# A change to a kernel

A Trainium2 kernel in raw Bass. Each change is traced through the code before it is run; then its result is given, and at the end why.

## The inputs

From the reference program:

~~~python
kernel_name = 'mk_gnn_resnorm_d1_gnn_r64_7f7786'
~~~

The reference program's inputs, by name, type and shape:

~~~text
x: float32 [50000, 160]
src: int32 [25000]
dst: int32 [25000]
edge_attr_4: float32 [25000, 4]
node_vec1: float32 [50000, 1]
L0_gnn_wm000: float32 [64, 1, 64]
L0_gnn_wm011: float32 [64, 1, 32]
L0_gnn_wm101: float32 [32, 1, 32]
L0_gnn_wm110: float32 [32, 1, 64]
L0_gnn_lm0: float32 [64, 64]
L0_gnn_lm1: float32 [32, 32]
L0_gnn_wu000: float32 [64, 64, 64]
L0_gnn_wu011: float32 [64, 32, 32]
L0_gnn_wu101: float32 [32, 64, 32]
L0_gnn_wu110: float32 [32, 32, 64]
L0_gnn_lu0: float32 [64, 64]
L0_gnn_lu1: float32 [32, 32]
~~~

## The kernel

This version passes the check below.

~~~python
import concourse.bass as bass
from concourse import mybir
from contextlib import ExitStack
import numpy as np
N, E, F0, F1, C = 50000, 25000, 64, 32, 160
P = 128
J = 4
T = P * J
TILES = -(-E // T)
COLS = TILES * J
EP = TILES * T
NX = N + P
JN = 8
JQ = 4
TN = P * JN
NT = -(-N // TN)
NB = 4
ROWS = NT * TN
ZSTEP = 7
EPS = 1e-5
S = 8
NC = 32
NG = 20
OPS = 4
NV = OPS * S
KF = 608
FRONT_PAD = 64
def x1_at(k):
    place = np.arange(F1)
    return 8 * ((place // 8 - k) % 4) + place % 8
def chunk_u(c):
    s, i = divmod(c, 4)
    return 32 * (s // 4) + 8 * i + 2 * (s % 4) + np.arange(2)
def selectors():
    row = np.arange(128)[:, None]
    m = np.arange(128)[None, :]
    live, r, tile = row % 32 < 24, row % 8, row // 32
    parts = [live & (r == 2 * n + m // 64) for n in range(4)]
    parts += [live & (r == 4 * n + m // 32) for n in range(2)]
    parts += [live & (8 * ((tile - k) % 4) + r == m % 32) for k in range(3)]
    return np.concatenate([np.broadcast_to(a, (128, 128)) for a in parts], 1)
SEL2, SEL4, REPX, NSEL = 0, 4, 6, 9
def constants():
    p = np.arange(128)
    return {
        "c_sel": (selectors(), "bfloat16"),
        "c_eyeb": (np.eye(128), "bfloat16"),
        "c_eye": (np.eye(128), "float32"),
        "c_fold": (p[:, None] % 64 == np.arange(64)[None, :], "float32"),
        "c_sum": (np.arange(60)[None, :] == 28 + p[:, None] // 32, "float32"),
        "c_earlier": (p[None, :] < p[:, None], "float32"),
        "c_dump": (N + p[:, None], "float32"),
    }
AUX_AT = {(0, 1): ["xt"],
          (1, 0): ["sx0"], (1, 1): ["sx1"], (1, 2): ["ul0"],
          (2, 0): ["ul1"], (2, 1): ["sx2"], (2, 2): ["sx3"],
          (3, 0): ["sx4"], (3, 1): ["ud0"], (3, 2): ["ft0"],
          (4, 0): ["ud1"], (4, 1): ["a1"], (4, 2): ["ft1"],
          (5, 0): ["ft2"], (5, 1): ["a2"], (5, 2): ["ft3"],
          (6, 0): ["ft4"], (6, 1): ["a3"], (6, 2): ["a0"],
          (7, 0): ["xr0"], (7, 1): ["xr1"], (7, 2): ["xr2"]}
ORDER = [a for at in sorted(AUX_AT) for a in AUX_AT[at]]
BACK = [a for a in ORDER if a[0] == "u"]
FRONT = [a for a in ORDER if a[0] != "u"]
NAUX = len(ORDER)
NFRONT = len(FRONT)
class Pos:
    def __init__(self, before, order):
        self.before = before
        self.at = {a: n for n, a in enumerate(order)}
    def after(self, name):
        return self.before + (self.at[name] + 1)
def prologue_pos():
    return Pos(0, FRONT)
def body_pos(t, back, front):
    order = [a for a in ORDER if (back and a in BACK) or (front and a in FRONT)]
    return Pos(NFRONT if isinstance(t, int) and t == 0 else t * NAUX + (2 * NFRONT - NAUX), order)
def tail_pos():
    return Pos((TILES - 1) * NAUX + (2 * NFRONT - NAUX) + len(BACK), BACK)
def build(nc, x, xT, xQ, idx, srcT, attr, wm, w000, w110, wt, wl, c_sel, c_eyeb, c_eye, c_fold, c_sum,
          c_earlier, c_dump, out):
    f32, b16, i32 = mybir.dt.float32, mybir.dt.bfloat16, mybir.dt.int32
    ALU, ACT, AX = mybir.AluOpType, mybir.ActivationFunctionType, mybir.AxisListType
    ctx = ExitStack()
    with ctx:
        def sb(name, shape, dt=f32):
            return ctx.enter_context(nc.sbuf_tensor(name, shape, dt))
        def sem(name):
            return ctx.enter_context(nc.semaphore(name))
        acc = nc.dram_tensor("acc", (ROWS, C), f32, kind="Internal").ap()
        sel = sb("sel", [128, NSEL, 128], b16)
        eyeb = sb("eyeb", [128, 128], b16)
        eye = sb("eye", [128, 128])
        fold = sb("fold", [128, 64])
        sum4 = sb("sum4", [128, 60])
        earlier = sb("earlier", [P, P])
        dump = sb("dump", [P, 1])
        zeros = sb("zeros", [P, 1, 2 * C])
        WM = sb("WM", [128, 5, 128])
        W000 = sb("W000", [128, NC, F0])
        W110 = sb("W110", [128, S, F0])
        WT = sb("WT", [128, S, 128])
        WL = sb("WL", [128, 2, 128])
        idx_all = sb("idx_all", [P, TILES * 2 * J], i32)
        attr_all = sb("attr_all", [P, COLS * 4])
        icur = sb("icur", [P, 2 * J], i32)
        acur = sb("acur", [P, J, 4])
        G = sb("G", [P, J, C])
        XI = sb("XI", [P, J, FRONT_PAD + C])
        R = sb("R", [P, J, C])
        F = sb("F", [P, J, KF])
        SX = sb("SX", [P, J, NG, 32], b16)
        FT = sb("FT", [128, 5, T])
        ST = sb("ST", [128, 2, 5, T], b16)
        RX = sb("RX", [128, 2, 7, T])
        XT = sb("XT", [128, 2, T])
        arena = sb("arena", [128, 36, T])
        PA = arena[:, 0:8, :].rearrange("p (g i) e -> p g i e", g=2)
        PB = arena[:, 8:20, :].rearrange("p (g k) e -> p g k e", g=4)
        QB = arena[:, 20:24, :].rearrange("p (g i) e -> p g i e", g=2)
        ZZ = arena[:, 24:36, :].rearrange("p (g n) e -> p g n e", g=2)
        flat_arena = arena[:, :, :].rearrange("p n e -> p (n e)")
        U0 = sb("U0", [128, T])
        U1 = sb("U1", [96, T])
        UL = sb("UL", [P, J, C])
        rows = sb("rows", [P, J, P], i32)
        srcf = sb("srcf", [P, J])
        same = sb("same", [P, J, P])
        prior = sb("prior", [P, J, P])
        dup = sb("dup", [P, J])
        todump = sb("todump", [P, J])
        sidx = sb("sidx", [P, J], i32)
        sizes = (TN, TN // JQ, JN * C, JN * C)
        starts = [NB * sum(sizes[:n]) for n in range(4)]
        xa, xb, ya, yo = (flat_arena[:, o:o + NB * w].rearrange("p (b f) -> p b f", b=NB)
                          for o, w in zip(starts, sizes))
        tail_arena = flat_arena[:, starts[3] + NB * sizes[3]:]
        stats, mv, ve, sd, r0, hv, rs, nb = (
            tail_arena[:, o * NB * JN:(o + w) * NB * JN].rearrange("p (b j w) -> p b j w", b=NB, w=w)
            for o, w in ((0, 6), (6, 2), (8, 1), (9, 1), (10, 1), (11, 1), (12, 1), (13, 1)))
        ve, sd, r0, hv, rs, nb = (a[:, :, :, 0] for a in (ve, sd, r0, hv, rs, nb))
        psum = ctx.enter_context(nc.psum_tensor("banks", [128, 8, 512], f32))
        low, high = psum[:, 0:3, :], psum[:, 3:5, :]
        aux, acc0, acc1 = psum[:, 5, :], psum[:, 6, :], psum[:, 7, :]
        quads = [psum[:, 0:3, :], psum[:, 3:6, :]]
        tables_in, consts_in = sem("tables_in"), sem("consts_in")
        msg_weights_in, weights_in = sem("msg_weights_in"), sem("weights_in")
        zeros_made, acc_zeroed = sem("zeros_made"), sem("acc_zeroed")
        pads_made = sem("pads_made")
        msg_weights_ready, weights_ready = sem("msg_weights_ready"), sem("weights_ready")
        wl_ready = sem("wl_ready")
        idx_cur, attr_cur = sem("idx_cur"), sem("attr_cur")
        parted, parted_v = sem("parted"), sem("parted_v")
        xj_in, xi_in = sem("xj_in"), sem("xi_in")
        hx_done, rx_done, mx_done, lx_done = sem("hx_done"), sem("rx_done"), sem("mx_done"), sem("lx_done")
        feat_pool, feat_copy = sem("feat_pool"), sem("feat_copy")
        aux_ready, aux_evac = sem("aux_ready"), sem("aux_evac")
        filled, made = sem("filled"), sem("made")
        q_half, q_made = sem("q_half"), sem("q_made")
        a_used, z_used, q_used = sem("a_used"), sem("z_used"), sem("q_used")
        acc_evac = sem("acc_evac")
        rows_in = sem("rows_in")
        srcf_made, same_made, idx_step = sem("srcf_made"), sem("same_made"), sem("idx_step")
        prior_made = sem("prior_made")
        sidx_made = sem("sidx_made")
        scattered = sem("scattered")
        nx_in = [sem(f"nx_in{b}") for b in range(NB)]
        na_in = [sem(f"na_in{b}") for b in range(NB)]
        n_lin = sem("n_lin")
        n_sum = sem("n_sum")
        n_stats, n_aggr, n_mv, n_sd = sem("n_stats"), sem("n_aggr"), sem("n_mv"), sem("n_sd")
        n_step, n_rs0, n_rs = sem("n_step"), sem("n_rs0"), sem("n_rs")
        n_norm = sem("n_norm")
        n_out = [sem(f"n_out{b}") for b in range(NB)]
        NCONST = 7 * 16
        srcT_rows = srcT.rearrange("(t j) p -> t j p", j=J)
        def op_after(t, s, o):
            return t * NV + (OPS * s + o + 1)
        block = ctx.enter_context(nc.Block())
        @block.sync
        def _(sp):
            sp.dma_start(idx_all[:, :], idx).then_inc(tables_in, 16)
            sp.dma_start(attr_all[:, :], attr).then_inc(tables_in, 16)
            for d, c in ((eye[:, :], c_eye), (eyeb[:, :], c_eyeb),
                         (sel[:, :, :].rearrange("p a b -> p (a b)"), c_sel),
                         (fold[:, :], c_fold), (sum4[:, :], c_sum), (earlier[:, :], c_earlier), (dump[:, :], c_dump)):
                sp.dma_start(d, c).then_inc(consts_in, 16)
            sp.dma_start(WM[:, :, :].rearrange("p a b -> p (a b)"), wm).then_inc(msg_weights_in, 16)
            sp.dma_start(WT[:, :, :].rearrange("p a b -> p (a b)"), wt).then_inc(weights_in, 16)
            sp.dma_start(W000[:, :, :].rearrange("p a b -> p (a b)"), w000).then_inc(weights_in, 16)
            sp.dma_start(W110[:, :, :].rearrange("p a b -> p (a b)"), w110).then_inc(weights_in, 16)
            sp.dma_start(WL[:, :, :].rearrange("p a b -> p (a b)"), wl).then_inc(weights_in, 16)
            def load_rows(t, first=False):
                if not first:
                    sp.wait_ge(same_made, t)
                sp.dma_start(rows[:, :, :], srcT_rows[t, :, :].rearrange("(a j) p -> a j p", a=1)
                             .to_broadcast((P, J, P))).then_inc(rows_in, 16)
            load_rows(0, first=True)
            sp.wait_ge(zeros_made, 1)
            with sp.Fori(0, NT // ZSTEP) as i:
                sp.wait_ge(made, i * OPS + OPS)
                for n in range(ZSTEP):
                    sp.dma_start(acc[bass.ds((i * ZSTEP + n) * TN, TN), :].rearrange(
                        "(p a r) c -> p a (r c)", p=P, r=2), zeros[:, :, :].to_broadcast((P, JN // 2, 2 * C))
                        ).then_inc(acc_zeroed, 16)
            with sp.Fori(1, TILES) as t:
                load_rows(t)
            def x_loads(n, b):
                sp.dma_start(xa[:, b, :], xT[0:128, bass.ds(n * TN, TN)]).then_inc(nx_in[b], 16)
                sp.dma_start(xb[:, b, :], xQ[:, bass.ds(n * (TN // JQ), TN // JQ)]).then_inc(nx_in[b], 16)
            def first_row(n):
                return N - TN if isinstance(n, int) and n == NT - 1 else n * TN
            def acc_load(n, b):
                sp.dma_start(ya[:, b, :], acc[bass.ds(first_row(n), TN), :].rearrange("(p j) c -> p (j c)", p=P)
                             ).then_inc(na_in[b], 16)
            sp.wait_ge(a_used, TILES * 2 * S)
            sp.wait_ge(z_used, TILES * S)
            sp.wait_ge(q_used, TILES * S // 2)
            for n in range(NB):
                x_loads(n, n)
            sp.wait_ge(scattered, 16 * J * TILES)
            for n in range(NB):
                acc_load(n, n)
            def next_loads(n, b):
                sp.wait_ge(n_lin, n - (NB - 1))
                x_loads(n, b)
                sp.wait_ge(n_norm, n - (NB - 1))
                acc_load(n, b)
            with sp.Fori(1, NT // NB) as i:
                for b in range(NB):
                    next_loads(NB * i + b, b)
            for n in range(NT // NB * NB, NT):
                next_loads(n, n % NB)
            for b in range(NB):
                sp.wait_ge(n_out[b], 16 * ((NT - b + NB - 1) // NB))
        @block.gpsimd
        def _(pool):
            pool.memset(SX[:, :, :, :], 0.0).then_inc(pads_made, 1)
            pool.memset(XI[:, :, 0:FRONT_PAD], 0.0).then_inc(pads_made, 1)
            pool.wait_ge(tables_in, 32)
            def gather_start(f, pos=None):
                if pos:
                    pool.wait_ge(xi_in, f * 64)
                    pool.wait_ge(xj_in, f * 64)
                pool.tensor_copy(icur[:, :], idx_all[:, bass.ds(f * (2 * J), 2 * J)]).then_inc(idx_cur, 1)
                pool.wait_ge(idx_cur, f + 1)
                if pos:
                    pool.wait_ge(feat_pool, f * 3)
                    pool.wait_ge(feat_copy, f * 2)
                    pool.wait_ge(hx_done, f)
                    pool.wait_ge(rx_done, f)
                    pool.wait_ge(aux_evac, pos.after("xt"))
                pool.sem_inc(parted, 1)
            def gather(j):
                pool.indirect_dma_start(G[:, j, :], None, x,
                                        bass.IndirectOffsetOnAxis(ap=icur[:, j:j + 1], axis=0)).then_inc(xj_in, 16)
                pool.indirect_dma_start(XI[:, j, FRONT_PAD:FRONT_PAD + C], None, x,
                                        bass.IndirectOffsetOnAxis(ap=icur[:, J + j:J + j + 1], axis=0)).then_inc(xi_in, 16)
            def split(a, n):
                return a[:, :, :, 8 * n:8 * n + 8]
            def by_group(a):
                return a.rearrange("p j (g r) -> p j g r", r=8)
            def rest_x(f, step):
                if step == 0:
                    pool.wait_ge(hx_done, f + 1)
                    pool.tensor_tensor(by_group(R[:, :, :]), by_group(XI[:, :, FRONT_PAD:FRONT_PAD + C]), split(SX, 0),
                                       ALU.subtract).then_inc(rx_done, 1)
                else:
                    pool.wait_ge(mx_done, f + 1)
                    pool.tensor_tensor(split(SX, 2), by_group(R[:, :, :]), split(SX, 1), ALU.subtract
                                       ).then_inc(lx_done, 1)
            def features(f, pos=None):
                pool.wait_ge(xj_in, f * 64 + 64)
                pool.wait_ge(attr_cur, f + 1)
                if pos:
                    pool.wait_ge(aux_evac, pos.after("xt"))
                a4 = acur[:, :, :].rearrange("p j (a u) -> p j a u", u=1)
                xj0 = G[:, :, 0:F0].rearrange("p j (a u) -> p j a u", a=1)
                xj1 = G[:, :, F0:C].rearrange("p j (k u) -> p j k u", k=3)
                by_a = F[:, :, 0:512].rearrange("p j (a u) -> p j a u", a=4)
                pool.tensor_tensor(by_a[:, :, :, 0:F0], xj0.to_broadcast((P, J, 4, F0)),
                                   a4.to_broadcast((P, J, 4, F0)), ALU.mult).then_inc(feat_pool, 1)
                pool.tensor_tensor(by_a[:, :, 0:3, F0:F0 + F1], xj1, a4[:, :, 3:4, :].to_broadcast((P, J, 3, F1)),
                                   ALU.mult).then_inc(feat_pool, 1)
                pool.tensor_tensor(F[:, :, 512:KF].rearrange("p j (k u) -> p j k u", k=3), xj1,
                                   a4[:, :, 0:3, :].to_broadcast((P, J, 3, F1)), ALU.mult).then_inc(feat_pool, 1)
            def scatter(b, j, pos, first=False):
                pool.wait_ge(aux_evac, pos.after(f"ud{j // 2}"))
                pool.wait_ge(sidx_made, b + 1)
                pool.wait_ge(acc_zeroed, 16 * NT)
                if not (first and j == 0):
                    pool.wait_ge(scattered, b * 64 + 16 * j)
                pool.sem_inc(parted, 1)
                pool.indirect_dma_start(acc, bass.IndirectOffsetOnAxis(ap=sidx[:, j:j + 1], axis=0), UL[:, j, :], None,
                                        compute_op=ALU.add).then_inc(scattered, 16)
            def add_components(t, m, fresh):
                g = 2 * (m % 2)
                q = QB[:, m % 2, :, :]
                pool.wait_ge(made, op_after(t, 2 * m + 1, 2))
                if not (fresh and m < 2):
                    pool.wait_ge(q_used, t * (S // 2) + (m - 1))
                pool.tensor_tensor(q, PB[:, g:g + 2, 0, :], PB[:, g:g + 2, 1, :], ALU.add).then_inc(q_half, 1)
                pool.wait_ge(q_half, t * (S // 2) + (m + 1))
                pool.tensor_tensor(q, q, PB[:, g:g + 2, 2, :], ALU.add).then_inc(q_made, 1)
            def mark_prior(b):
                pool.wait_ge(same_made, b + 1)
                if not (isinstance(b, int) and b == 0):
                    pool.wait_ge(sidx_made, b)
                pool.tensor_tensor(prior[:, :, :], same[:, :, :],
                                   earlier[:, :].rearrange("p (a e) -> p a e", a=1).to_broadcast((P, J, P)),
                                   ALU.mult).then_inc(prior_made, 1)
            def body(t, back, front):
                pos = body_pos(t, back, front)
                first = isinstance(t, int) and t == 1
                f, b, fresh = t + 1, t - 1, not back
                gathers = front and not (isinstance(t, int) and t + 2 >= TILES)
                if front:
                    rest_x(f, 0)
                    rest_x(f, 1)
                if back:
                    mark_prior(b)
                add_components(t, 0, fresh)
                if front:
                    features(f, pos)
                add_components(t, 1, fresh)
                if gathers:
                    gather_start(t + 2, pos)
                    gather(0)
                if back:
                    scatter(b, 0, pos, first)
                if gathers:
                    gather(1)
                if back:
                    scatter(b, 1, pos)
                add_components(t, 2, fresh)
                if gathers:
                    gather(2)
                    gather(3)
                if back:
                    scatter(b, 2, pos)
                    scatter(b, 3, pos)
                add_components(t, 3, fresh)
            gather_start(0)
            for j in range(J):
                gather(j)
            rest_x(0, 0)
            rest_x(0, 1)
            features(0)
            gather_start(1, prologue_pos())
            for j in range(J):
                gather(j)
            pool.wait_ge(consts_in, NCONST)
            body(0, False, True)
            with pool.Fori(0, (TILES - 3) // 2) as i:
                body(2 * i + 1, True, True)
                body(2 * i + 2, True, True)
            body(TILES - 2, True, True)
            body(TILES - 1, True, False)
            mark_prior(TILES - 1)
            tail = tail_pos()
            for j in range(J):
                scatter(TILES - 1, j, tail)
        @block.scalar
        def _(act):
            copy = ACT.Copy
            def scale(done, parts):
                for ap, c in parts:
                    act.activation(ap, ap, copy, scale=c).then_inc(done, 1)
            r96 = 96.0 ** -0.5
            def scale_message_weights():
                act.wait_ge(msg_weights_in, 16)
                scale(msg_weights_ready, ((WM[0:96, 0:3, :], r96), (WM[96:128, 0:3, :], 32.0 ** -0.5),
                                          (WM[0:64, 3, :], r96), (WM[64:128, 3, :], 0.125),
                                          (WM[0:96, 4, :], (3.0 * 96.0) ** -0.5)))
            def scale_weights():
                act.wait_ge(weights_in, 16 * 4)
                scale(weights_ready, ((WT[:, :, :], 1.0 / 64), (W000[:, :, :], 5120.0 ** -0.5),
                                      (W110[:, :, :], (3.0 * 5120.0) ** -0.5), (WL[0:64, 0, :], 0.125),
                                      (WL[64:128, 0, :], 32.0 ** -0.5), (WL[:, 1, :], 32.0 ** -0.5)))
            def load_attr(f, first=False):
                if not first:
                    act.wait_ge(feat_pool, f * 3)
                act.activation(acur[:, :, :].rearrange("p j a -> p (j a)"), attr_all[:, bass.ds(f * (4 * J), 4 * J)],
                               copy).then_inc(attr_cur, 1)
            def split_x(f, step):
                whole = XI[:, :, FRONT_PAD:FRONT_PAD + C] if step == 0 else R[:, :, :]
                if step == 0:
                    act.wait_ge(xi_in, f * 64 + 64)
                else:
                    act.wait_ge(rx_done, f + 1)
                act.activation(SX[:, :, :, 8 * step:8 * step + 8], whole.rearrange("p j (g r) -> p j g r", r=8), copy
                               ).then_inc((hx_done, mx_done)[step], 1)
            def copy_features(f):
                act.wait_ge(xj_in, f * 64 + 64)
                act.activation(F[:, :, 0:384].rearrange("p j (k u) -> p j k u", k=3)[:, :, :, 96:128],
                               G[:, :, F0:C].rearrange("p j (k u) -> p j k u", k=3), copy).then_inc(feat_copy, 1)
                act.activation(F[:, :, 448:512], G[:, :, 0:F0], copy).then_inc(feat_copy, 1)
            def evac(dst, pos, name, ps):
                act.wait_ge(aux_ready, pos.after(name))
                act.activation(dst, ps, copy).then_inc(aux_evac, 1)
            def piece(name, t, par, pos, first=False):
                n = int(name[2:] or 0) if name[0] != "a" else int(name[1])
                other = 1 - par
                if name == "xt":
                    evac(XT[64:128, other, :], pos, name, aux[64:128, 0:T])
                elif name.startswith("sx"):
                    evac(ST[:, other, n, :], pos, name, aux[:, 0:T])
                elif name.startswith("ft"):
                    r = 96 if n == 4 else 128
                    evac(FT[0:r, n, :], pos, name, aux[0:r, 0:T])
                elif name.startswith("xr"):
                    evac(RX[:, other, 1 + n, :], pos, name, aux[:, 0:T])
                elif name[0] == "a":
                    evac(RX[:, other, 3 + n if n else 0, :], pos, name, aux[:, 0:T])
                else:
                    if name == "ul0" and not first:
                        act.wait_ge(scattered, (t - 1) * 64)
                    evac(UL[:, 2 * n:2 * n + 2, :], pos, name, aux[:, 0:2 * C].rearrange("p (j c) -> p j c", j=2))
            def acc_out(b):
                act.wait_ge(a_used, b * (2 * S) + 2 * S)
                act.wait_ge(z_used, b * S + S)
                act.wait_ge(q_used, b * (S // 2) + S // 2)
                act.activation(U0[:, :], acc0[:, 0:T], copy).then_inc(acc_evac, 1)
                act.activation(U1[:, :], acc1[0:96, 0:T], copy).then_inc(acc_evac, 1)
            def body(t, par, back, front):
                pos = body_pos(t, back, front)
                first = isinstance(t, int) and t == 1
                for s in range(S):
                    if front and s == 0:
                        load_attr(t + 1)
                        split_x(t + 1, 0)
                        split_x(t + 1, 1)
                    if front and s == 2:
                        copy_features(t + 1)
                    for point in range(3):
                        for name in AUX_AT.get((s, point), []):
                            if name in pos.at:
                                piece(name, t, par, pos, first)
                    if back and s == 0:
                        acc_out(t - 1)
            act.wait_ge(tables_in, 32)
            load_attr(0, first=True)
            scale_message_weights()
            scale_weights()
            act.wait_ge(pads_made, 1)
            split_x(0, 0)
            split_x(0, 1)
            copy_features(0)
            pro = prologue_pos()
            for name in FRONT:
                piece(name, 0, 1, pro)
            body(0, 0, False, True)
            with act.Fori(0, (TILES - 3) // 2) as i:
                body(2 * i + 1, 1, True, True)
                body(2 * i + 2, 0, True, True)
            body(TILES - 2, 1, True, True)
            body(TILES - 1, 0, True, False)
            tail = tail_pos()
            acc_out(TILES - 1)
            for name in BACK:
                piece(name, TILES, 1, tail)
            def node_sd(n, b):
                act.wait_ge(n_mv, n + 1)
                act.activation(sd[:, b, :], ve[:, b, :], ACT.Sqrt).then_inc(n_sd, 1)
            def node_norm(n, b, left):
                act.wait_ge(n_rs, n + 1)
                if left is not None:
                    act.wait_ge(n_out[b], left * 16)
                for j in range(JN):
                    last = act.activation(yo[:, b, j * C:(j + 1) * C], ya[:, b, j * C:(j + 1) * C], ACT.Identity,
                                          bias=nb[:, b, j:j + 1], scale=rs[:, b, j:j + 1])
                last.then_inc(n_norm, 1)
                act.wait_ge(n_norm, n + 1)
                if isinstance(n, int) and n == NT - 1:
                    act.wait_ge(n_out[(n - 1) % NB], 16 * ((n - 1) // NB + 1))
                row = N - TN if isinstance(n, int) and n == NT - 1 else n * TN
                act.dma_start(out[bass.ds(row, TN), :].rearrange("(p j) c -> p (j c)", p=P), yo[:, b, :]
                              ).then_inc(n_out[b], 16)
            node_sd(0, 0)
            for n in range(NB):
                node_sd(n + 1, (n + 1) % NB)
                node_norm(n, n, None)
            with act.Fori(1, NT // NB) as i:
                for b in range(NB):
                    node_sd(NB * i + (b + 1), (b + 1) % NB)
                    node_norm(NB * i + b, b, i)
            for n in range(NT // NB * NB, NT):
                if n + 1 < NT:
                    node_sd(n + 1, (n + 1) % NB)
                node_norm(n, n % NB, n // NB)
        @block.vector
        def _(dve):
            def repeats(b, step, first=False):
                if step == 0:
                    dve.tensor_copy(srcf[:, :], idx_all[:, bass.ds(b * (2 * J) + J, J)]).then_inc(srcf_made, 1)
                    dve.wait_ge(srcf_made, b + 1)
                    dve.wait_ge(rows_in, b * 16 + 16)
                    for j in range(J):
                        last = dve.tensor_scalar(same[:, j, :], rows[:, j, :], srcf[:, j:j + 1], None, ALU.is_equal)
                    last.then_inc(same_made, 1)
                elif step == 1:
                    dve.wait_ge(prior_made, b + 1)
                    dve.tensor_reduce(dup[:, :], prior[:, :, :], AX.X, ALU.add).then_inc(idx_step, 1)
                    dve.tensor_scalar(todump[:, :], srcf[:, :], -1.0, dump[:, 0:1], ALU.mult, ALU.add
                                      ).then_inc(idx_step, 1)
                else:
                    dve.wait_ge(idx_step, b * 3 + 2)
                    dve.scalar_tensor_tensor(todump[:, :], dup[:, :], 1.0, todump[:, :], ALU.min, ALU.mult
                                             ).then_inc(idx_step, 1)
                    dve.wait_ge(idx_step, b * 3 + 3)
                    if not first:
                        dve.wait_ge(scattered, b * 64)
                    dve.tensor_tensor(sidx[:, :], todump[:, :], srcf[:, :], ALU.add).then_inc(sidx_made, 1)
            def body(t, par, back, front):
                pos = prologue_pos() if isinstance(t, int) and t == 0 else None
                def replicated(name):
                    if pos:
                        dve.wait_ge(aux_evac, pos.after(name))
                    else:
                        former = NFRONT - 1 - FRONT.index(name)
                        if isinstance(t, int) and t == 1:
                            dve.wait_ge(aux_evac, 2 * NFRONT - former)
                        else:
                            dve.wait_ge(aux_evac, t * NAUX + (2 * NFRONT - NAUX - former))
                for s in range(S):
                    h = s % 2
                    used = back or s >= 2
                    if used:
                        dve.wait_ge(a_used, t * (2 * S) + (2 * s - 3))
                    if s == 0:
                        replicated("a0")
                    a0 = RX[:, par, 0:1, :].to_broadcast((128, 2, T))
                    dve.wait_ge(filled, op_after(t, s, 0))
                    dve.tensor_tensor(PA[:, h, 0:2, :], low[:, 0:2, 0:T], a0, ALU.mult).then_inc(made, 1)
                    if used:
                        dve.wait_ge(a_used, t * (2 * S) + (2 * s - 2))
                    dve.wait_ge(filled, op_after(t, s, 1))
                    dve.tensor_tensor(PA[:, h, 2:4, :], high[:, 0:2, 0:T], a0, ALU.mult).then_inc(made, 1)
                    if s % 2 == 0 and (back or s >= 4):
                        dve.wait_ge(q_made, t * (S // 2) + (s // 2 - 1))
                    dve.wait_ge(filled, op_after(t, s, 2))
                    dve.tensor_tensor(PB[:, s % 4, :, :], low[:, 0:3, 0:T], RX[:, par, 4:7, :], ALU.mult
                                      ).then_inc(made, 1)
                    if used:
                        dve.wait_ge(z_used, t * S + (s - 1))
                    if s == 0:
                        replicated("xr2")
                    dve.wait_ge(filled, op_after(t, s, 3))
                    dve.tensor_tensor(ZZ[:, h, :, :].rearrange("p (n k) e -> p n k e", n=2),
                                      high[:, 0:2, 0:T].rearrange("p n (k e) -> p n k e", k=1)
                                      .to_broadcast((128, 2, 3, T)),
                                      RX[:, par, 1:7, :].rearrange("p (n k) e -> p n k e", n=2), ALU.mult
                                      ).then_inc(made, 1)
                    if back and s < 3:
                        repeats(t - 1, s, isinstance(t, int) and t == 1)
            dve.memset(zeros[:, :, :], 0.0).then_inc(zeros_made, 1)
            dve.wait_ge(tables_in, 32)
            dve.wait_ge(consts_in, NCONST)
            body(0, 0, False, True)
            with dve.Fori(0, (TILES - 3) // 2) as i:
                body(2 * i + 1, 1, True, True)
                body(2 * i + 2, 0, True, True)
            body(TILES - 2, 1, True, True)
            body(TILES - 1, 0, True, False)
            for step in range(3):
                repeats(TILES - 1, step)
            dve.wait_ge(weights_ready, 6)
            for n in range(2):
                dve.scalar_tensor_tensor(WL[:, n, :], eye[:, :], 2.0, WL[:, n, :], ALU.mult, ALU.add
                                         ).then_inc(wl_ready, 1)
            def node_stats(n, b, group):
                dve.wait_ge(n_lin, n + 1)
                dve.wait_ge(na_in[b], (group + 1) * 16)
                y = ya[:, b, :].rearrange("p (j c) -> p j c", j=JN)
                lin = quads[b % 2]
                dve.tensor_tensor(y[:, :, 0:128], lin[:, 0:2, :].rearrange("p q (j c) -> p (q j) c", c=128),
                                  y[:, :, 0:128], ALU.add).then_inc(n_sum, 1)
                dve.tensor_tensor(y[:, :, 128:C], lin[:, 2, 0:JN * 32].rearrange("p (j c) -> p j c", c=32),
                                  y[:, :, 128:C], ALU.add).then_inc(n_sum, 1)
                dve.wait_ge(n_sum, n * 2 + 2)
                for j in range(JN):
                    last = dve.bn_stats(stats[:, b, j, :], ya[:, b, j * C:(j + 1) * C])
                last.then_inc(n_stats, 1)
                dve.wait_ge(n_stats, n + 1)
                dve.sem_inc(parted_v, 1)
                for j in range(JN):
                    last = dve.bn_aggr(mv[:, b, j, :], stats[:, b, j, :])
                last.then_inc(n_aggr, 1)
                dve.wait_ge(n_aggr, n + 1)
                dve.tensor_scalar(ve[:, b, :], mv[:, b, :, 1], EPS, None, ALU.add).then_inc(n_mv, 1)
            def node_scale(n, b):
                dve.wait_ge(n_sd, n + 1)
                dve.reciprocal(r0[:, b, :], sd[:, b, :]).then_inc(n_step, 1)
                dve.wait_ge(n_step, n * 4 + 1)
                dve.tensor_tensor(hv[:, b, :], r0[:, b, :], r0[:, b, :], ALU.mult).then_inc(n_step, 1)
                dve.wait_ge(n_step, n * 4 + 2)
                dve.tensor_tensor(hv[:, b, :], hv[:, b, :], ve[:, b, :], ALU.mult).then_inc(n_step, 1)
                dve.wait_ge(n_step, n * 4 + 3)
                dve.tensor_scalar(hv[:, b, :], hv[:, b, :], -0.5, 1.5, ALU.mult, ALU.add).then_inc(n_step, 1)
                dve.wait_ge(n_step, n * 4 + 4)
                dve.tensor_tensor(rs[:, b, :], r0[:, b, :], hv[:, b, :], ALU.mult).then_inc(n_rs0, 1)
                dve.wait_ge(n_rs0, n + 1)
                dve.scalar_tensor_tensor(nb[:, b, :], mv[:, b, :, 0], -1.0, rs[:, b, :], ALU.mult, ALU.mult
                                         ).then_inc(n_rs, 1)
            for n in range(NB):
                node_stats(n, n, 0)
                if n:
                    node_scale(n - 1, n - 1)
            with dve.Fori(1, NT // NB) as i:
                for b in range(NB):
                    node_stats(NB * i + b, b, i)
                    node_scale(NB * i + (b - 1), (b - 1) % NB)
            for n in range(NT // NB * NB, NT):
                node_stats(n, n % NB, n // NB)
                node_scale(n - 1, (n - 1) % NB)
            node_scale(NT - 1, (NT - 1) % NB)
        @block.tensor
        def _(pe):
            def cols(j):
                return slice(j * P, (j + 1) * P)
            def free_of(t, s, o, fresh):
                if fresh and OPS * s + o < 2:
                    return
                pe.wait_ge(made, t * NV + (OPS * s + o - 1))
            def fill_a(t, s, half, par, fresh):
                free_of(t, s, half, fresh)
                banks = (low, high)[half]
                for q in range(2):
                    i = 2 * half + q
                    r = slice(32 * i, 32 * i + 32)
                    last = pe.matmul(banks[:, q, 0:T], sel[r, SEL2 + s % 4, :], ST[r, par, s // 4, :],
                                     start=True, stop=True)
                last.then_inc(filled, 1)
            def fill_b(t, s, par, fresh):
                free_of(t, s, 2, fresh)
                for k in range(3):
                    i = (s // 2 + k) % 4
                    r = slice(32 * i, 32 * i + 32)
                    last = pe.matmul(low[:, k, 0:T], sel[r, SEL4 + s % 2, :], ST[r, par, 2 + k, :], start=True, stop=True)
                last.then_inc(filled, 1)
            def fill_z(t, s, par, fresh):
                free_of(t, s, 3, fresh)
                pe.matmul(high[:, 0, 0:T], WT[0:64, s, :], RX[0:64, par, 0, :], start=True, stop=True)
                pe.matmul(high[:, 1, 0:T], WT[64:128, s, :], XT[64:128, par, :], start=True, stop=True
                          ).then_inc(filled, 1)
            def contract_a(t, s, half):
                pe.wait_ge(made, op_after(t, s, half))
                for q in range(2):
                    i = 2 * half + q
                    last = pe.matmul(acc0[64 * q:64 * q + 64, 0:T], W000[:, 4 * s + i, :], PA[:, s % 2, i, :],
                                     start=(s == 0 and half == 0), stop=False)
                last.then_inc(a_used, 1)
            def contract_b(t, m):
                pe.wait_ge(q_made, t * (S // 2) + (m + 1))
                for q in range(2):
                    last = pe.matmul(acc0[64 * q:64 * q + 64, 0:T], W110[:, 2 * m + q, :], QB[:, m % 2, q, :],
                                     start=False, stop=(m == S // 2 - 1))
                last.then_inc(q_used, 1)
            def sums(t, s):
                pe.wait_ge(made, op_after(t, s, 3))
                for n in range(2):
                    for k in range(3):
                        last = pe.matmul(acc1[32 * k:32 * k + 32, 0:T], sum4[:, 28 - 4 * s:60 - 4 * s],
                                         ZZ[:, s % 2, 3 * n + k, :], start=(s == 0 and n == 0),
                                         stop=(s == S - 1 and n == 1))
                last.then_inc(z_used, 1)
            def piece(name, t, par, pos):
                f, b, other = t + 1, t - 1, 1 - par
                n = int(name[2:] or 0) if name[0] != "a" else int(name[1])
                if name == "xt":
                    pe.wait_ge(xi_in, f * 64 + 64)
                elif name == "sx0":
                    pe.wait_ge(lx_done, f + 1)
                elif name == "ft0":
                    pe.wait_ge(feat_pool, f * 3 + 3)
                    pe.wait_ge(feat_copy, f * 2 + 2)
                elif name == "ul0":
                    pe.wait_ge(acc_evac, b * 2 + 2)
                elif name == "ud0":
                    pe.wait_ge(same_made, b + 1)
                before = pos.before + pos.at[name]
                if not (isinstance(before, int) and before == 0):
                    pe.wait_ge(aux_evac, before)
                if name == "xt":
                    for j in range(J):
                        last = pe.transpose(aux[:, cols(j)], XI[:, j, 0:128], eye[:, :])
                elif name.startswith("sx"):
                    for j in range(J):
                        last = pe.matmul(aux[:, cols(j)], SX[:, j, 4 * n:4 * n + 4, :].rearrange("p g r -> p (g r)"),
                                         eyeb[:, :], start=True, stop=True)
                elif name.startswith("ft"):
                    w = 96 if n == 4 else 128
                    for j in range(J):
                        last = pe.transpose(aux[0:w, cols(j)], F[:, j, 128 * n:128 * n + w], eye[:, :])
                elif name.startswith("xr"):
                    last = pe.matmul(aux[:, 0:T], sel[:, REPX + n, :], ST[:, other, 2 + n, :], start=True, stop=True)
                elif name == "a0":
                    pe.matmul(aux[:, 0:T], WM[:, 3, :], FT[:, 3, :], start=True, stop=False)
                    last = pe.matmul(aux[:, 0:T], WM[0:96, 4, :], FT[0:96, 4, :], start=False, stop=True)
                elif name[0] == "a":
                    last = pe.matmul(aux[:, 0:T], WM[:, n - 1, :], FT[:, n - 1, :], start=True, stop=True)
                else:
                    for q in range(2):
                        j, o = 2 * n + q, q * C
                        if name[1] == "l":
                            pe.matmul(aux[:, o:o + F0], U0[:, cols(j)], fold[:, :], start=True, stop=True)
                            last = pe.transpose(aux[:, o + F0:o + C], U1[:, cols(j)], eye[0:96, 0:96])
                        else:
                            last = pe.matmul(aux[:, o:o + C], same[:, j, :], UL[:, j, :], start=True, stop=True)
                last.then_inc(aux_ready, 1)
            def body(t, par, back, front):
                pos = body_pos(t, back, front)
                fresh = not back
                def pieces(s, point):
                    for name in AUX_AT.get((s, point), []):
                        if name in pos.at:
                            piece(name, t, par, pos)
                for s in range(S):
                    u, v = (t, s - 1) if s else (t - 1, S - 1)
                    lagging = s > 0 or back
                    fill_a(t, s, 1, par, fresh)
                    if lagging and s != 1:
                        contract_a(u, v, 0)
                    fill_b(t, s, par, fresh)
                    pieces(s, 0)
                    fill_z(t, s, par, fresh)
                    if s == 1:
                        if back:
                            pe.wait_ge(acc_evac, t * 2)
                        contract_a(u, v, 0)
                    if lagging:
                        sums(u, v)
                    pieces(s, 1)
                    if s + 1 < S:
                        fill_a(t, s + 1, 0, par, fresh)
                    elif front:
                        fill_a(t + 1, 0, 0, 1 - par, False)
                    if lagging:
                        contract_a(u, v, 1)
                    pieces(s, 2)
                    if s % 2 == 0 and lagging:
                        contract_b(u, (s // 2 - 1) % (S // 2))
            pe.wait_ge(consts_in, NCONST)
            pe.wait_ge(pads_made, 2)
            pe.wait_ge(msg_weights_ready, 5)
            pro = prologue_pos()
            for name in FRONT:
                piece(name, -1, 1, pro)
            pe.wait_ge(weights_ready, 6)
            fill_a(0, 0, 0, 0, True)
            body(0, 0, False, True)
            with pe.Fori(0, (TILES - 3) // 2) as i:
                body(2 * i + 1, 1, True, True)
                body(2 * i + 2, 0, True, True)
            body(TILES - 2, 1, True, True)
            body(TILES - 1, 0, True, False)
            contract_a(TILES - 1, S - 1, 0)
            sums(TILES - 1, S - 1)
            contract_a(TILES - 1, S - 1, 1)
            contract_b(TILES - 1, S // 2 - 1)
            tail = tail_pos()
            for name in BACK:
                piece(name, TILES, 1, tail)
            pe.wait_ge(wl_ready, 2)
            pe.wait_ge(aux_evac, tail.after("ud1"))
            def node_lin(n, b, group, reuse):
                if reuse:
                    pe.wait_ge(n_sum, n * 2 - 2)
                pe.wait_ge(nx_in[b], (group + 1) * 32)
                lin = quads[b % 2]
                for j in range(JN):
                    pe.matmul(lin[:, j // 4, (j % 4) * 128:(j % 4 + 1) * 128], xa[:, b, j * P:(j + 1) * P], WL[:, 0, :],
                              start=True, stop=True)
                for q in range(JN // JQ):
                    last = pe.matmul(lin[:, 2, q * 128:(q + 1) * 128], xb[:, b, q * P:(q + 1) * P], WL[:, 1, :],
                                     start=True, stop=True)
                last.then_inc(n_lin, 1)
            for n in range(NB):
                node_lin(n, n, 0, n >= 2)
            with pe.Fori(1, NT // NB) as i:
                for b in range(NB):
                    node_lin(NB * i + b, b, i, True)
            for n in range(NT // NB * NB, NT):
                node_lin(n, n % NB, n // NB, True)
_INS = ["x", "xT", "xQ", "idx", "srcT", "attr", "wm", "w000", "w110", "wt", "wl",
        "c_sel", "c_eyeb", "c_eye", "c_fold", "c_sum", "c_earlier", "c_dump"]
def weight_layouts(w):
    wm000, wm011, wm101, wm110 = (np.asarray(w[n])[:, 0, :] for n in ("wm000", "wm011", "wm101", "wm110"))
    lm0, lm1, lu0, lu1 = (np.asarray(w[n]) for n in ("lm0", "lm1", "lu0", "lu1"))
    wm = np.zeros((128, 5, 128), np.float32)
    for k in range(3):
        u = x1_at(k)
        wm[:, k, :] = np.tile(np.concatenate([wm011, wm101[u], lm1[u]], 0), (1, 4))
        wm[32 * k:32 * k + 32, 4, :] = np.tile(wm110[u], (1, 2))
    wm[:, 3, :] = np.tile(np.concatenate([wm000, lm0], 0), (1, 2))
    wu000, wu011, wu101, wu110 = (np.asarray(w[n]) for n in ("wu000", "wu011", "wu101", "wu110"))
    w000 = np.stack([wu000[chunk_u(c)].reshape(128, F0) for c in range(NC)], 1)
    w110 = wu110.reshape(S, 128, F0).transpose(1, 0, 2)
    wt = np.concatenate([wu101.transpose(1, 2, 0).reshape(F0, S * 128), wu011.transpose(0, 2, 1).reshape(F0, S * 128)], 0)
    wl = np.zeros((128, 2, 128), np.float32)
    wl[0:64, 0, 0:64] = lu0
    for q in range(2):
        wl[64 + 32 * q:96 + 32 * q, 0, 64 + 32 * q:96 + 32 * q] = lu1
    for q in range(JQ):
        wl[32 * q:32 * q + 32, 1, 32 * q:32 * q + 32] = lu1
    return {"wm": wm.reshape(128, -1), "w000": w000.reshape(128, -1), "w110": w110.reshape(128, -1), "wt": wt,
            "wl": wl.reshape(128, -1)}
def kernel(x, src, dst, edge_attr_4, node_vec1, **w):
    import ml_dtypes
    import concourse.bacc as _bacc
    from concourse.bass_utils import run_bass_kernel_spmd as _run
    x = np.asarray(x)
    by_k = x[:, F0:].reshape(N, F1, 3).transpose(0, 2, 1)
    xk = np.concatenate([x[:, :F0], by_k.reshape(N, 3 * F1)], 1)
    table = np.zeros((NX, C), np.float32)
    table[:N, :F0] = x[:, :F0]
    for k in range(3):
        table[:N, F0 + F1 * k:F0 + F1 * (k + 1)] = by_k[:, k, x1_at(k)]
    tiled = np.concatenate([xk[:(NT - 1) * TN], xk[N - TN:]], 0)
    xT = tiled.reshape(NT, P, JN, C).transpose(3, 0, 2, 1).reshape(C, NT * TN)
    xQ = tiled.reshape(NT, P, JN // JQ, JQ, C)[..., 128:].transpose(3, 4, 0, 2, 1).reshape(128, NT * TN // JQ)
    def padded(a, fill):
        a = np.asarray(a)
        return np.concatenate([a, np.full((EP - E,) + a.shape[1:], fill, a.dtype)], 0)
    src_p = padded(src, NX - 1).reshape(P, TILES, 1, J)
    dst_p = padded(dst, 0).reshape(P, TILES, 1, J)
    arrays = {
        "x": table, "xT": xT[:128], "xQ": xQ,
        "idx": np.concatenate([dst_p, src_p], 2).reshape(P, TILES * 2 * J),
        "srcT": src_p.reshape(P, COLS).T, "attr": padded(edge_attr_4, 0).reshape(P, COLS * 4),
    }
    arrays |= weight_layouts({k[len("L0_gnn_"):]: v for k, v in w.items()})
    for name, (a, dt) in constants().items():
        arrays[name] = np.asarray(a, dtype=ml_dtypes.bfloat16 if dt == "bfloat16" else dt)
    arrays = {k + "_dram": np.ascontiguousarray(v) for k, v in arrays.items()}
    nc = _bacc.Bacc("TRN2", target_bir_lowering=False, num_devices=1)
    args = [nc.dram_tensor(n + "_dram", arrays[n + "_dram"].shape, mybir.dt.from_np(arrays[n + "_dram"].dtype),
                           kind="ExternalInput").ap() for n in _INS]
    out = nc.dram_tensor("out_dram", (N, C), mybir.dt.float32, kind="ExternalOutput").ap()
    build(nc, *args, out)
    got = _run(nc, [arrays], core_ids=[0]).results[0]["out_dram"]
    return np.concatenate([got[:, :F0], got[:, F0:].reshape(N, 3, F1).transpose(0, 2, 1).reshape(N, 3 * F1)], 1)
~~~

## The check

Each version is built for the chip and then run in the instruction-level simulator with its race detector on. The run must end, and the outputs must be finite and agree with the reference within bounds. A version can fail by a data race, a semaphore race, a deadlock, NaN or inf, wrong values, a read of memory that it has not written, or a refusal by the build. The simulator fills memory that was never written with NaN and refuses most reads of bytes that still belong to an earlier tile.

## Change 1, to the kernel above

~~~diff
--- before.py
+++ after.py
@@ -52,13 +52,16 @@
         "c_dump": (N + p[:, None], "float32"),
     }
 AUX_AT = {(0, 1): ["xt"],
-          (1, 0): ["sx0"], (1, 1): ["sx1"], (1, 2): ["ul0"],
-          (2, 0): ["ul1"], (2, 1): ["sx2"], (2, 2): ["sx3"],
-          (3, 0): ["sx4"], (3, 1): ["ud0"], (3, 2): ["ft0"],
-          (4, 0): ["ud1"], (4, 1): ["a1"], (4, 2): ["ft1"],
-          (5, 0): ["ft2"], (5, 1): ["a2"], (5, 2): ["ft3"],
-          (6, 0): ["ft4"], (6, 1): ["a3"], (6, 2): ["a0"],
-          (7, 0): ["xr0"], (7, 1): ["xr1"], (7, 2): ["xr2"]}
+          (1, 0): ["sx0"], (1, 1): ["sx1"], (1, 2): ["sx2"],
+          (2, 0): ["ul0"], (2, 1): ["ul1"], (2, 2): ["sx3"],
+          (3, 0): ["ft0"], (3, 1): ["sx4"], (3, 2): ["ud0"],
+          (4, 0): ["a1"], (4, 1): ["ft1"], (4, 2): ["ud1"],
+          (5, 0): ["a2"], (5, 1): ["ft2"], (5, 2): ["xr0"],
+          (6, 0): ["a3"], (6, 1): ["ft3"], (6, 2): ["ft4"],
+          (7, 0): ["a0"], (7, 1): ["xr1"], (7, 2): ["xr2"]}
+IN_LOW = [a for (s, point), names in AUX_AT.items() if point == 2 for a in names]
+NEEDS = {"xr0": "sx2", "xr1": "sx3", "xr2": "sx4", "a1": "ft0", "a2": "ft1", "a3": "ft2", "a0": "ft4",
+         "ud0": "ul0", "ud1": "ul1"}
 ORDER = [a for at in sorted(AUX_AT) for a in AUX_AT[at]]
 BACK = [a for a in ORDER if a[0] == "u"]
 FRONT = [a for a in ORDER if a[0] != "u"]
@@ -67,9 +70,14 @@
 class Pos:
     def __init__(self, before, order):
         self.before = before
+        self.order = order
         self.at = {a: n for n, a in enumerate(order)}
     def after(self, name):
         return self.before + (self.at[name] + 1)
+    def bank_free(self, name):
+        same = [n + 1 for a, n in self.at.items() if n < self.at[name] and (a in IN_LOW) == (name in IN_LOW)]
+        made_from = [self.at[NEEDS[name]] + 1] if name in NEEDS else []
+        return self.before + max([0] + same + made_from)
 def prologue_pos():
     return Pos(0, FRONT)
 def body_pos(t, back, front):
@@ -141,7 +149,9 @@
         ve, sd, r0, hv, rs, nb = (a[:, :, :, 0] for a in (ve, sd, r0, hv, rs, nb))
         psum = ctx.enter_context(nc.psum_tensor("banks", [128, 8, 512], f32))
         low, high = psum[:, 0:3, :], psum[:, 3:5, :]
-        aux, acc0, acc1 = psum[:, 5, :], psum[:, 6, :], psum[:, 7, :]
+        spare, acc0, acc1 = psum[:, 5, :], psum[:, 6, :], psum[:, 7, :]
+        def bank_of(name):
+            return low[:, 2, :] if name in IN_LOW else spare
         quads = [psum[:, 0:3, :], psum[:, 3:6, :]]
         tables_in, consts_in = sem("tables_in"), sem("consts_in")
         msg_weights_in, weights_in = sem("msg_weights_in"), sem("weights_in")
@@ -401,6 +411,7 @@
             def piece(name, t, par, pos, first=False):
                 n = int(name[2:] or 0) if name[0] != "a" else int(name[1])
                 other = 1 - par
+                aux = bank_of(name)
                 if name == "xt":
                     evac(XT[64:128, other, :], pos, name, aux[64:128, 0:T])
                 elif name.startswith("sx"):
@@ -645,16 +656,18 @@
                           ).then_inc(filled, 1)
             def contract_a(t, s, half):
                 pe.wait_ge(made, op_after(t, s, half))
-                for q in range(2):
-                    i = 2 * half + q
-                    last = pe.matmul(acc0[64 * q:64 * q + 64, 0:T], W000[:, 4 * s + i, :], PA[:, s % 2, i, :],
+                for q in range(4):
+                    i = 2 * half + q // 2
+                    o = 32 * (q % 2)
+                    last = pe.matmul(acc0[32 * q:32 * q + 32, 0:T], W000[:, 4 * s + i, o:o + 32], PA[:, s % 2, i, :],
                                      start=(s == 0 and half == 0), stop=False)
                 last.then_inc(a_used, 1)
             def contract_b(t, m):
                 pe.wait_ge(q_made, t * (S // 2) + (m + 1))
-                for q in range(2):
-                    last = pe.matmul(acc0[64 * q:64 * q + 64, 0:T], W110[:, 2 * m + q, :], QB[:, m % 2, q, :],
-                                     start=False, stop=(m == S // 2 - 1))
+                for q in range(4):
+                    o = 32 * (q % 2)
+                    last = pe.matmul(acc0[32 * q:32 * q + 32, 0:T], W110[:, 2 * m + q // 2, o:o + 32],
+                                     QB[:, m % 2, q // 2, :], start=False, stop=(m == S // 2 - 1))
                 last.then_inc(q_used, 1)
             def sums(t, s):
                 pe.wait_ge(made, op_after(t, s, 3))
@@ -678,7 +691,8 @@
                     pe.wait_ge(acc_evac, b * 2 + 2)
                 elif name == "ud0":
                     pe.wait_ge(same_made, b + 1)
-                before = pos.before + pos.at[name]
+                aux = bank_of(name)
+                before = pos.bank_free(name)
                 if not (isinstance(before, int) and before == 0):
                     pe.wait_ge(aux_evac, before)
                 if name == "xt":
@@ -719,27 +733,33 @@
                     u, v = (t, s - 1) if s else (t - 1, S - 1)
                     lagging = s > 0 or back
                     fill_a(t, s, 1, par, fresh)
+                    pieces(s, 0)
+                    if s:
+                        if AUX_AT.get((s - 1, 2), ["none"])[0] in pos.at:
+                            pe.wait_ge(aux_evac, pos.after(AUX_AT[s - 1, 2][0]))
+                    elif back:
+                        pe.wait_ge(aux_evac, pos.before)
+                    fill_b(t, s, par, fresh)
                     if lagging and s != 1:
                         contract_a(u, v, 0)
-                    fill_b(t, s, par, fresh)
-                    pieces(s, 0)
                     fill_z(t, s, par, fresh)
+                    if s == 1 and back:
+                        pe.wait_ge(acc_evac, t * 2)
+                    if lagging:
+                        sums(u, v)
                     if s == 1:
-                        if back:
-                            pe.wait_ge(acc_evac, t * 2)
                         contract_a(u, v, 0)
                     if lagging:
-                        sums(u, v)
-                    pieces(s, 1)
+                        contract_a(u, v, 1)
+                    if s % 2 == 0 and lagging:
+                        contract_b(u, (s // 2 - 1) % (S // 2))
                     if s + 1 < S:
                         fill_a(t, s + 1, 0, par, fresh)
                     elif front:
+                        pe.wait_ge(aux_evac, pos.after("sx4"))
                         fill_a(t + 1, 0, 0, 1 - par, False)
-                    if lagging:
-                        contract_a(u, v, 1)
+                    pieces(s, 1)
                     pieces(s, 2)
-                    if s % 2 == 0 and lagging:
-                        contract_b(u, (s // 2 - 1) % (S // 2))
             pe.wait_ge(consts_in, NCONST)
             pe.wait_ge(pads_made, 2)
             pe.wait_ge(msg_weights_ready, 5)
@@ -747,6 +767,7 @@
             for name in FRONT:
                 piece(name, -1, 1, pro)
             pe.wait_ge(weights_ready, 6)
+            pe.wait_ge(aux_evac, NFRONT)
             fill_a(0, 0, 0, 0, True)
             body(0, 0, False, True)
             with pe.Fori(0, (TILES - 3) // 2) as i:
@@ -754,8 +775,8 @@
                 body(2 * i + 2, 0, True, True)
             body(TILES - 2, 1, True, True)
             body(TILES - 1, 0, True, False)
+            sums(TILES - 1, S - 1)
             contract_a(TILES - 1, S - 1, 0)
-            sums(TILES - 1, S - 1)
             contract_a(TILES - 1, S - 1, 1)
             contract_b(TILES - 1, S // 2 - 1)
             tail = tail_pos()
~~~

### Trace

1. Hunks in order.
- `AUX_AT` is reordered. `IN_LOW` names the point-2 pieces (sx2, sx3, ud0, ud1, xr0, ft4, xr2), and `NEEDS` lists piece-to-piece dependencies.
- `Pos.bank_free` replaces the strict "previous piece evacuated" count.
- `aux` becomes `spare` (bank 5) or `low[:, 2, :]` (bank 2), chosen by `bank_of`. ACT and PE `piece` both use it.
- `contract_a` and `contract_b` use four 32-column matmuls into bank 6 instead of two 64-column ones.
- PE `body` is reordered, with new `aux_evac` waits before `fill_b` and before the next tile's `fill_a`.
- After the prologue PE waits `aux_evac` >= NFRONT. In the tail, `sums` goes first.

2. Who else uses bank 2? `fill_a` half 0 writes `low[:, 0:2]`, banks 0 and 1. `fill_b` writes `low[:, 0:3]`, and DVE op 2 reads it. A point-2 piece must therefore follow DVE op 2 of its step. `pieces(s, 2)` comes after `fill_a(t, s + 1, 0)`, whose `free_of` waits `made` >= 32t + 4(s+1) - 1 = 32t + 4s + 3, which is `op_after(t, s, 2)`. At s=7 with front, `fill_a(t+1, 0, 0)` waits 32(t+1) - 1 = 32t + 31, again op 2 of s=7. Without front, s=7 holds no back piece. This direction is ordered.

3. Can `fill_b` overwrite bank 2 before ACT has copied the piece? At s >= 1 PE waits `pos.after(AUX_AT[s - 1, 2][0])` if that name is in the body. At s=1 the key (0, 2) is absent and "none" is not in `pos.at`, so there is no wait and also no piece. In body 0, ud0 and ud1 are absent, and the earlier low piece sx3 was already awaited at s=3. In the last body only ud0 and ud1 sit in bank 2, awaited at s=4 and s=5. At s=0 with back, `pos.before` covers xr2 of the tile before. At t=0 the NFRONT wait covers the prologue. ACT's read of bank 2 is thus over before each `fill_b`, and the DVE read follows `filled`.

4. Is `bank_free` enough inside each bank? For the first piece of either bank it gives `pos.before`, meaning every older piece was evacuated. For sx3 it gives sx2's count; for sx1 it gives sx0's. `aux_evac` is raised by ACT alone in ORDER, so a count names a definite piece. PE issues points 0, 1, 2 in the same order, and the PSUM page of the Trainium skill says matmuls complete in program order, so `aux_ready` counts keep their meaning too.

5. Do pieces read evacuated data? xr0, xr1, xr2 read ST 2, 3, 4, and `NEEDS` names sx2, sx3, sx4. a1, a2, a3 read FT 0, 1, 2, with ft0, ft1, ft2 named. a0 reads FT 3 and FT 4; only ft4 is named, but ft3 (6,1) precedes ft4 (6,2) in ACT's order, which covers it. ud0 and ud1 read the UL halves of ul0 and ul1, and both are named. U0 and U1 come under `acc_evac` >= 2b+2.

6. Do fills read complete operands now that PE no longer waits on every piece? `fill_a(t+1, 0, 0)` reads ST 0 of the other parity and waits sx4. `fill_b`, `fill_z` and the rest of tile t+1 follow, or rest on, the wait on `pos.before`. `fill_a(t+1, 0, 1)` precedes that wait, but sx0 was covered by sx4. No gap.

7. Does DVE's `replicated` still count right? FRONT is now xt, sx0, sx1, sx2, sx3, ft0, sx4, a1, ft1, a2, ft2, xr0, a3, ft3, ft4, a0, xr1, xr2: 18 names. a0 has index 15, so `former` = 2. At t=1 the wait is 36 - 2 = 34, exactly a0 of body 0 (18 + 16). Op 2 reads RX 4 to 6 (a1 to a3), all before a0. Op 3 waits xr2, the last. For later t no back name lies after a0, so subtracting 2 holds.

8. Write-after-read on evacuation targets. ACT writes RX, ST, XT and FT after `aux_ready` of a PE piece that stands behind `made` waits of tile t. Readers of the opposite parity of RX, ST and XT belonged to tile t-1, so DVE and PE are done with them; FT has a single slot, and its readers are PE pieces of the body before, ahead of the ft piece whose `aux_ready` ACT waits for. The earlier slot of xr0, (5,2), is still far inside tile t. UL's evacuation keeps `scattered` >= 64(t-1). SX is rewritten by ACT after it evacuated sx4 of the previous tile, and by Pool after `mx_done`. `same` is read by ud1 at (4,2); DVE rewrites it after op 3 of the next tile's s=0, whose `filled` follows ud1 on PE.

9. Contractions: `contract_a` for half 0 writes partitions 0:32 and 32:64 from chunk i=0 with columns 0:32 and 32:64, and 64:96 and 96:128 from i=1. This is the former result. `start` at s=0, half 0 clears each of the four quadrants separately, one matmul each, so no clear hits another's partial sum. `contract_b` uses `2 * m + q // 2` and `q // 2`, which match. Is output partition 96 legal? The TensorE page lists column tiles starting at 0, 32, 64 and 96 with M=32; all are K=128, so there is one row tile. Legal.

10. Accumulator reuse: at s=1 with back, `acc_evac` >= 2t now stands before `sums(t, 0)`, the first writer of bank 7, and before `contract_a(t, 0, 0)`, the first writer of bank 6. At s=0 the old tile's halves, `sums` and `contract_b(t-1, 3)` all run before. `a_used` still rises half 0 then half 1, two per step, so DVE's 2s-3 and 2s-2 refer to the same contractions.

11. Could the new order deadlock? PE at step s contracts step s-1, and those waits need `made` of s-1, whose fills are all issued by then. `fill_z` needs op 1 of s, fed by `fill_a(t, s, 1)`; DVE op 1 needs `a_used` 2s-2, from PE step s-1. `fill_a(s+1, 0)` needs op 2, fed by `fill_b`.
- `contract_b(t, 0)` at s=2 needs Pool's `add_components(t, 0)`, which needs op 2 of s=1. m=1 at s=4 precedes any scatter in Pool's order. m=2 at s=6 lies behind `scatter(b, 0)` and `scatter(b, 1)`, which need ud0 at (3,2), already issued.
- m=3 at the next s=0 lies behind ud1 at (4,2), likewise issued.
- ft0 at (3,0), ahead of `fill_b(3)`, needs `features`, behind op 2 of s=1 and xt's evacuation, both earlier. sx0 at (1,0) needs `rest_x`, which depends on the already issued gathers and ACT's split.
- `acc_out` on ACT stands after xt, which PE issues at the end of s=0 without needing `acc_out`.
No cycle.

12. Ends: the prologue's sx2 has `before` = 0 and bank 2 is untouched, so skipping its wait is sound. In the tail, `sums(TILES-1, 7)` has waited for all of `made`, so ud0 may take bank 2; ul0 and ul1 stay in bank 5. `node_lin` waits ud1's evacuation. Every former `aux` use is under the local name set by `bank_of`.

13. Weighing: no fault was found. The riskiest new access is a point-2 piece in bank 2 between DVE's op 2 read and the next `fill_b`. It is closed by `free_of` in `fill_a(t, s + 1, 0, par, fresh)` on one side and by `pe.wait_ge(aux_evac, pos.after(AUX_AT[s - 1, 2][0]))` on the other. The remaining doubt is an unseen builder check on the 96-partition output. The forecast is a pass.

Verdict before the run: it passes the check (chance of passing: 86 in 100).

### Result

The version passed the check. It also gave the right result on a Trainium2 chip.

## Why change 1 passed

A near version failed with a data race:

~~~text
PsumBankConflict: PSUM bank conflict (core 0): PE WRITE(banks) and the earlier Activation READ(banks) both use PSUM bank 7, partitions 0-31, and nothing orders them: the earlier instruction is Activation instruction #63 and engine PE is only synchronized with Activation instructions through #61.
Prior Instruction I-1045 : ACT Activation out=[dt.float32@U1_set:[[512, 96], [1, 512]]] in=[dt.float32@banks_set+3584:[[4096, 96], [1, 512]], 0, 1, 0] func=ActivationFunctionType.Copy  update:S[acc_evac]++1
[cut]
~~~

From that version to this one:

~~~diff
--- before.py
+++ after.py
@@ -76,6 +76,7 @@
         return self.before + (self.at[name] + 1)
     def bank_free(self, name):
-        same = [n for a, n in self.at.items() if n < self.at[name] and (a in IN_LOW) == (name in IN_LOW)]
-        return self.before + (max(same) + 1 if same else 0)
+        same = [n + 1 for a, n in self.at.items() if n < self.at[name] and (a in IN_LOW) == (name in IN_LOW)]
+        made_from = [self.at[NEEDS[name]] + 1] if name in NEEDS else []
+        return self.before + max([0] + same + made_from)
 def prologue_pos():
     return Pos(0, FRONT)
@@ -692,6 +693,4 @@
                     pe.wait_ge(same_made, b + 1)
                 aux = bank_of(name)
-                if name in NEEDS:
-                    pe.wait_ge(aux_evac, pos.after(NEEDS[name]))
                 before = pos.bank_free(name)
                 if not (isinstance(before, int) and before == 0):
@@ -745,9 +744,9 @@
                         contract_a(u, v, 0)
                     fill_z(t, s, par, fresh)
+                    if s == 1 and back:
+                        pe.wait_ge(acc_evac, t * 2)
                     if lagging:
                         sums(u, v)
                     if s == 1:
-                        if back:
-                            pe.wait_ge(acc_evac, t * 2)
                         contract_a(u, v, 0)
                     if lagging:
~~~

The most fragile spot is the reuse of the accumulator banks at s == 1. `sums(u, v)` is moved ahead of `contract_a(u, v, 0)`, and `sums(t, 0)` is the new tile's first writer of bank 7, which ACT may still be copying out in `act.activation(U1[:, :], acc1[0:96, 0:T], copy)`. In this version `pe.wait_ge(acc_evac, t * 2)` stands before `sums`. The count 2t means that both copies of each of t tiles are done, so bank 6 and bank 7 are both free.

The near version kept that wait under `if s == 1:`, after `sums`. Its message fits: ACT #63 reads the `banks` tensor at +3584 = 7 × 512, that is bank 7, and updates `acc_evac`, while PE is synchronized only through #61. The PE instruction is not named, but in the loop only `sums` writes bank 7 and only `sums(t, 0)` stood between ACT's copy and the wait, so it is the `sums(t, 0)` matmul whose output is `acc1[0:32]`. In the kernel before the change, the same wait was safe because `sums` came after it.

The deciding rule is in the message, and the PSUM page agrees: two engines on one bank and quadrant must be ordered.

Bank 2 is shared safely as well. `free_of` inside `fill_a(t, s + 1, 0, par, fresh)` puts a point-2 piece after DVE's read, and `pe.wait_ge(aux_evac, pos.after(AUX_AT[s - 1, 2][0]))` holds back the next `fill_b`; for xr2 at s = 7 the same is done by `fill_a(t + 1, 0, 0, 1 - par, False)` and by `pe.wait_ge(aux_evac, pos.before)`.

The trace in hindsight. The forecast was right. Step 10 decided it: it names `sums(t, 0)` as first writer of bank 7 and places `acc_evac` >= 2t before it. Step 13 ranked bank 2 as riskier, but the near version failed at the place closed in step 10.

Step 4 is false in "For the first piece of either bank it gives `pos.before`": in the last body and the tail ud0 is the first bank 2 piece, and `NEEDS` makes its count `pos.before + 1`, after ul0. The access stays ordered.

The 18 FRONT names, index 15 for a0 and the wait of 34 recount correctly. The pass settles the doubt about the output at partition 96 for the builder; the chip run also gave the right result.

To carry over. When PE work on several accumulator banks is reordered around one evacuation wait, check that the wait still precedes the first new write to each bank it protects, not only the bank whose writer it stood beside.
